# A change to a kernel

A Trainium2 kernel in raw Bass. Each change is traced through the code before it is run; then its result is given, and at the end why.

## The inputs

From the reference program:

~~~python
kernel_name = 'mk_gps_d2_gnn_r16_a771d1'
~~~

The reference program's inputs, by name, type and shape:

~~~text
x: float32 [625, 1024]
src: int32 [20000]
dst: int32 [20000]
edge_type_8: int32 [20000]
L0_gnn_weight: float32 [8, 1024, 1024]
L0_gnn_root: float32 [1024, 1024]
L0_gnn_bias: float32 [1024]
L0_gnn_w_gate: float32 [2048, 1024]
L0_gnn_b_gate: float32 [1024]
L0_mix_Wq: float32 [1024, 1024]
L0_mix_bq: float32 [1024]
L0_mix_Wk: float32 [1024, 1024]
L0_mix_bk: float32 [1024]
L0_mix_Wv: float32 [1024, 1024]
L0_mix_bv: float32 [1024]
L0_mix_Wo: float32 [1024, 1024]
L0_mix_bo: float32 [1024]
L0_ffn_q_nw: float32 [255, 1024]
L0_ffn_q_nb: float32 [255]
L0_ffn_q_w1: float32 [256, 1024, 16]
L0_ffn_q_b1: float32 [256, 16]
L0_ffn_q_w2: float32 [256, 16, 1024]
L0_ffn_q_b2: float32 [256, 1024]
L0_ffn_k_nw: float32 [255, 1024]
L0_ffn_k_nb: float32 [255]
L0_ffn_k_w1: float32 [256, 1024, 16]
L0_ffn_k_b1: float32 [256, 16]
L0_ffn_k_w2: float32 [256, 16, 1024]
L0_ffn_k_b2: float32 [256, 1024]
L0_ffn_v_nw: float32 [255, 1024]
L0_ffn_v_nb: float32 [255]
L0_ffn_v_w1: float32 [256, 1024, 16]
L0_ffn_v_b1: float32 [256, 16]
L0_ffn_v_w2: float32 [256, 16, 1024]
L0_ffn_v_b2: float32 [256, 1024]
L0_ffn_f_nw: float32 [255, 1024]
L0_ffn_f_nb: float32 [255]
L0_ffn_f_w1: float32 [256, 1024, 16]
L0_ffn_f_b1: float32 [256, 16]
L0_ffn_f_w2: float32 [256, 16, 1024]
L0_ffn_f_b2: float32 [256, 1024]
L1_gnn_W: float32 [1024, 1024]
L1_gnn_b: float32 [1024]
L1_mix_Wq: float32 [1024, 1024]
L1_mix_bq: float32 [1024]
L1_mix_Wk: float32 [1024, 1024]
L1_mix_bk: float32 [1024]
L1_mix_Wv: float32 [1024, 1024]
L1_mix_bv: float32 [1024]
L1_mix_Wo: float32 [1024, 1024]
L1_mix_bo: float32 [1024]
L1_ffn_index_b: int32 [128]
L1_ffn_index_t: int32 [128]
L1_ffn_sw1: float32 [512, 1024]
L1_ffn_sb1: float32 [512]
L1_ffn_sw2: float32 [512, 1024]
L1_ffn_sb2: float32 [512]
L1_ffn_sw3: float32 [1024, 512]
L1_ffn_sb3: float32 [1024]
L1_ffn_s_ln_g: float32 [512]
L1_ffn_s_ln_b: float32 [512]
L1_ffn_sg_w: float32 [1, 1024]
L1_ffn_sg_b: float32 [1]
L1_ffn_eg_w: float32 [8, 1024]
L1_ffn_eg_b: float32 [8]
L1_ffn_exp_bias: float32 [8]
L1_ffn_ew1: float32 [8, 512, 1024]
L1_ffn_eb1: float32 [8, 512]
L1_ffn_ew2: float32 [8, 512, 1024]
L1_ffn_eb2: float32 [8, 512]
L1_ffn_ew3: float32 [8, 1024, 512]
L1_ffn_eb3: float32 [8, 1024]
L1_ffn_sel_ln_g: float32 [512]
L1_ffn_sel_ln_b: float32 [512]
~~~

## The kernel

This version passes the check below. Parts that the changes do not touch are left out, as marked.

~~~python
from contextlib import ExitStack
import numpy as np
import concourse.bass as bass
from concourse import mybir
F32 = mybir.dt.float32
BF16 = mybir.dt.bfloat16
F32R = mybir.dt.float32r
I32 = mybir.dt.int32
U32 = mybir.dt.uint32
U16 = mybir.dt.uint16
F16 = mybir.dt.float16
ALU = mybir.AluOpType
ACT = mybir.ActivationFunctionType
AX_X = mybir.AxisListType.X
N = 625
T = 125
NT = N // T
HC = 313
NC2 = 2 * HC
D = 1024
P = 128
KC = D // P
R = 8
E = 20000
E_P = 125
BUCKETS = R * NT
PACK = 2 * P
HEAD = 64
LEAVES = 256
LEAF_W = 16
# ... lines 31 to 35 left out
RUNS = {"q": [(0, 9), (9, STEPS)], "k": [(0, STEPS)], "v": [(0, STEPS)], "f": [(0, STEPS)]}
# ... lines 37 to 41 left out
RING = 8
PAIRS = 4
PACKS = (E + BUCKETS * (PACK - 1)) // PACK
PACKS += PACKS % 2
HEADS = 16
# ... lines 47 to 51 left out
COLS = {}
_at = 0
for _name, _n in [("gnn0_b", 8), ("gate_b", 8), ("mix0_bq", 8), ("mix0_bo", 8),
                  ("q_nb", 2), ("k_nb", 2), ("v_nb", 2), ("f_nb", 2),
                  ("q_b1", GROUPS), ("k_b1", GROUPS), ("v_b1", GROUPS), ("f_b1", GROUPS),
                  ("row_leaf", GROUPS), ("rights", 2),
                  ("gnn1_b", 8), ("mix1_bq", 8), ("mix1_bo", 8),
                  ("sb1", 4), ("sb2", 4), ("sb3", 8), ("ln_g", 4), ("ln_b", 4)]:
# ... lines 60 to 68 left out
    return [(f"order_{f}", 1), (f"sorted_{f}", 1), (f"plan_{f}", 1)]
# ... lines 70 to 83 stand in the diff
    at = BESIDE.index((name, m))
    return range(at * PACKS // len(BESIDE), (at + 1) * PACKS // len(BESIDE))
AT, SLOT, JOB = {}, [], {}
def _job(name, i, slot):
    AT[name, i] = len(SLOT)
# ... lines 89 to 95 stand in the diff
                  + [("nodes_q0", 1), ("nodes_q1", 1), ("nodes_k0", 1), ("leaves_q", 2), ("nodes_k1", 1)]
# ... lines 97 to 104 left out
                  + [(f"ln2_in{_t}", 1) for _t in range(NT)] + [("x_turn", NT), ("agg_l1", 8), ("rowsum", 1)]
                  + [("ln2_back", NT), ("gcn", 8)] + mix_jobs(1)
# ... lines 107 to 113 stand in the diff
            _job(_name, _i, BESIDE.index((_name, _i)) % 2)
            _next = 1 + BESIDE.index((_name, _i)) % 2
# ... lines 116 to 118 left out
        if (_name, _i) in (("gate_x", 1), ("rel0", 1)):
# ... lines 120 to 128 left out
    for part, (first, last) in enumerate(RUNS[f]):
# ... lines 130 to 142 left out
class Count:
# ... lines 144 to 147 left out
    def next(self, by=1):
        self.n += by
        return self.now()
# ... lines 151 to 158 left out
    def leave(self, turns_left, per):
# ... lines 160 to 166 stand in the diff
    ctx = ExitStack()
    with ctx:
# ... lines 169 to 172 left out
        def rounded_view(name, of, n, skip=0):
            return nc.alloc_sbuf_tensor_at(name, [P, n], F32R, offset=at_byte[of] + 4 * skip)
        def sem(name):
            return ctx.enter_context(nc.semaphore(name))
        x_dram, res_dram, xn_dram = (nc.dram_tensor(n, (P, KC, NC2), F32).ap()
# ... lines 178 to 180 left out
        big = sb("big", [P, 7, 5120])
        ring = [sb(f"ring{i}", [P, 1024]) for i in range(RING)]
        asum_wide = sb("asum", [P, NT * NC2 + 2])
        asum = asum_wide[:, 0:NT * NC2].rearrange("p (t n) -> p t n", t=NT)
        tmp_a = sb("tmp_a", [P, 1024])
        tmp_b = sb("tmp_b", [P, 1024])
        mu = sb("mu", [P, NC2])
        rstd = sb("rstd", [P, NC2])
        ident = sb("ident", [P, P])
        ones = sb("ones", [P, P])
# ... lines 191 to 195 left out
        iota_n = sb("iota_n", [P, NC2])
        shifted = sb("shifted", [P, 2 * 2 * KC])
# ... lines 198 to 203 left out
        X, XN, B2, B3, B4, B5, B6 = (feat(i) for i in range(7))
        RES, NORMED = (X, XN), (XN, X)
        assert E == E_P * chunks
        packs = PACKS
        slots = 2 * packs
        area = big[:, 4:7, :].rearrange("p a n -> p (a n)")
# ... lines 210 to 216 stand in the diff
        place_i = area[0:E_P, 13120:13120 + chunks].bitcast(I32)
        edge_i = area[0:E_P, 13280:13280 + 3 * chunks].bitcast(I32).rearrange("p (a c) -> p a c", a=3)
# ... lines 219 to 221 left out
        before_b, in_part, in_all, packs_b, ends_b, first_b, packs_bi = (
            area[0:E_P, 14720 + BUCKETS * i:14720 + BUCKETS * (i + 1)] for i in range(7))
# ... lines 224 to 229 stand in the diff
        dst_hot = [asum_flat[:, 736 + NC2 * u:736 + NC2 * (u + 1)].bitcast(BF16).rearrange(
            "p (c n) -> p c n", c=2) for u in range(2)]
        pack_out = [asum_flat[0:T, 1990 + HC * u:1990 + HC * (u + 1)].bitcast(BF16) for u in range(2)]
        iota_h = asum_flat[:, 2616:2616 + HC].bitcast(F16)
# ... lines 234 to 240 left out
        def blocks_of(part):
# ... lines 242 to 257 stand in the diff
                return dense_slot[(5, m) if m < 5 else (2, m - 5)]
# ... lines 259 to 262 left out
        mean_parts = parts_view("mean", 0, 1)
# ... lines 264 to 297 left out
        def halves(ap):
            return ap.rearrange("p (h c) -> p h c", h=2)
# ... lines 300 to 303 left out
        product_ready = sem("product_ready")
        psum_free = [sem(f"psum_free{i}") for i in range(PAIRS)]
# ... lines 306 to 314 left out
        xn_rows_spilled = sem("xn_rows_spilled")
# ... lines 316 to 325 left out
        blank_ready = sem("blank_ready")
# ... lines 327 to 345 stand in the diff
        counts_back = sem("counts_back")
# ... lines 347 to 370 left out
        rows_free = sem("rows_free")
        rows_in = sem("rows_in")
        front_rows_in = sem("front_rows_in")
# ... lines 374 to 386 left out
        shared = sb("hid_plan_heads", [P, 1024])
# ... lines 388 to 394 stand in the diff
        leaf_i = sb("leaf_i", [P, 4, NT], I32)
# ... lines 396 to 446 left out
        ln_scale = [turns_ln[0:T, 28 + u:29 + u] for u in range(2)]
# ... lines 448 to 457 stand in the diff
# ... lines 458 to 478 left out
        moe_loads = [(eb_flat, eb12), (sel_gb, sel_rows), (eb3_sb, eb3)]
        def await_taken(eng, n):
            for s in range(PAIRS):
                if uses(n, s):
                    eng.wait_ge(psum_free[s], uses(n, s))
        def await_one(eng, n):
            eng.wait_ge(psum_free[SLOT[n]], uses(n, SLOT[n]) + 1)
# ... lines 486 to 545 left out
        def _(pool):
# ... lines 547 to 558 left out
            pool.dma_start(xn_rows_dram, rows_of_slot(2)).then_inc(xn_rows_spilled, 16)
            pool.wait_ge(places_ready, 1)
            for c in range(chunks):
                pool.indirect_dma_start(
# ... lines 563 to 585 stand in the diff
# ... lines 586 to 624 left out
            def heads_rest(hp):
                pool.wait_ge(heads_high, hp + 1)
                pool.tensor_tensor(blocks_of(heads_parts[1])[:, hp, :], B2[:, hp, :],
                                   blocks_of(heads_parts[0])[:, hp, :].bitcast(F32),
                                   ALU.subtract).then_inc(heads_low, 1)
# ... lines 630 to 694 left out
            await_taken(pool, JOB["turn_q"] + NT)
            rows_back_in("v", order_i[:, 3, :])
            await_taken(pool, JOB["scores"] + NT)
            pool.dma_start(tab, tree_tab).then_inc(tables_in, 16)
            pool.wait_ge(operands_ready, stage("found_f"))
            gather_b2("f")
            await_one(pool, output_job("f", 12))
            pool.dma_start(B3, x_dram).then_inc(x_back, 16)
# ... lines 703 to 717 stand in the diff
            pool.wait_ge(product_ready, AT["o1", KC - 1] + 1)
            for dst, src in pick_loads:
# ... lines 720 to 726 stand in the diff
        def _(pe):
# ... lines 728 to 730 left out
            def mm(o, lhsT, rhs, start, stop, inc=None):
                ins = pe.matmul(o, lhsT, rhs, start=start, stop=stop)
                if inc is not None:
                    ins.then_inc(inc, 1)
                elif held[0]:
                    ins.then_inc(pieces_used, held[0])
                    held[0] = 0
                return ins
            def begin(n=None):
                n = job.n if n is None else n
                if uses(n, SLOT[n]):
                    pe.wait_ge(psum_free[SLOT[n]], job.before(n))
                return ps[SLOT[n]]
            def taken_all():
                await_taken(pe, job.n)
# ... lines 746 to 750 left out
            def feature_major(lhs_rhs, between=()):
# ... lines 752 to 759 stand in the diff
                           product_ready if (k, h) == (last, 1) else None)
                job.next()
# ... lines 762 to 768 stand in the diff
                        ins = pe.matmul(acc[0:T, 512 * h:512 * h + HC], src_hot[n % 3][:, c, :],
                                        dst_hot[n % 2][:, c, HC * h:HC * (h + 1)], start=c == 0,
                                        stop=c == 1)
                ins.then_inc(product_ready, 1)
                job.next()
# ... lines 774 to 777 left out
            def split_rows(high, parts, wait, of_input=None, between=()):
# ... lines 779 to 781 left out
# ... lines 782 to 789 stand in the diff
# ... lines 790 to 804 left out
            def dense_rows(name, m, parts, of_input=None, between=()):
                split_rows(high_of(name, m), parts, lambda: weights_parted(name, m), of_input, between)
# ... lines 807 to 834 left out
            def weight_block(act, n_out=8, name=None):
                for m in range(n_out):
                    weight_rows(act, packs_beside(name, m))
# ... lines 838 to 891 left out
            def mix(layer):
                keys, values = k_tok[layer], v_tok[layer]
# ... lines 894 to 939 stand in the diff
# ... lines 940 to 1192 left out
            acc = begin()
# ... lines 1194 to 1200 stand in the diff
                   product_ready if h else None)
# ... lines 1202 to 1253 left out
        def _(act):
            told = Count()
            def out_taken(j):
                await_one(act, j)
            def out_ready_at(j):
                act.wait_ge(product_ready, j + 1)
                return ps[SLOT[j]]
# ... lines 1261 to 1280 left out
            def narrow(x):
                return halves(x[:, 0:NC2])
            def mix_tokens(layer):
# ... lines 1284 to 1293 left out
                for t in range(NT):
# ... lines 1295 to 1303 stand in the diff
                else:
                    for m in range(3):
# ... lines 1306 to 1350 stand in the diff
                at = dense_first + KC * DENSE.index(name) + m
                act.wait_ge(piece_in[at % RING], 16 * (at // RING + 1))
                if name == "gcn" and m >= 2:
                    act.wait_ge(product_ready, AT["gcn", m - 2] + 1)
# ... lines 1355 to 1361 left out
            def take_packs(name, m):
                for n in packs_beside(name, m):
                    j = AT["pack", n]
                    p = out_ready_at(j)
                    if n >= 2:
                        act.wait_ge(pack_added, n - 1)
                    act.activation(halves(pack_out[n % 2]), halves(p[0:T, :])[:, :, 0:HC],
                                   ACT.Copy).then_inc(psum_free[SLOT[j]], 1)
# ... lines 1370 to 1420 left out
            def take_block(name, m, dst, bias):
                j = AT[name, m]
                act.activation(halves(dst[:, m, :]), halves(out_ready_at(j)[:])[:, :, 0:HC], ACT.Identity,
                               bias=col[:, COLS[bias] + m:COLS[bias] + m + 1]).then_inc(psum_free[SLOT[j]], 1)
            await_taken(act, JOB["ln0_back4"] + 1)
            act.dma_start(xn_dram, XN).then_inc(xn_spilled, 16)
# ... lines 1427 to 1454 stand in the diff
                if m >= 2:
# ... lines 1456 to 1459 left out
                act.activation(high_slot[m % 2], ring[m][:], ACT.Copy).then_inc(high_ready, 1)
# ... lines 1461 to 1471 left out
            for r in range(R):
                for m in range(2):
                    weights_high(r, m)
                for m in range(KC):
                    p = out_ready_at(AT[f"agg{r}", m])
                    act.activation(halves(mean_high[:, m, :]), halves(p[:])[:, :, 0:HC],
                                   ACT.Copy).then_inc(sums_high, 1)
                if r == 0:
                    act.wait_ge(counts_stored, 16)
                    act.wait_ge(counts_added, 1)
                    for t in range(NT):
                        act.activation(x_high[:, t, :], tok(3)[:, t, :], ACT.Copy).then_inc(x_high_ready, 1)
                if r + 1 < R:
# ... lines 1485 to 1490 stand in the diff
                    weights_high(r, m)
                if r == 0:
                    act.wait_ge(heavy_x_in, 16)
                    act.activation(x_heavy_round, x_heavy, ACT.Copy).then_inc(heavy_x_ready, 1)
# ... lines 1495 to 1591 left out
        def _(v):
            job = Count()
            heard = Count()
            def product(rows=P):
                v.wait_ge(product_ready, job.now() + 1)
                p = pair(job.n, rows)
                job.next()
                return p
# ... lines 1600 to 1604 left out
            def freed():
                return psum_free[SLOT[job.n - 1]]
            def scalar_done():
                v.wait_ge(from_scalar, heard.next())
            def bias(name, k=0):
                return col[:, COLS[name] + k:COLS[name] + k + 1]
# ... lines 1611 to 1677 left out
            def turned_rest(j, t, had):
# ... lines 1679 to 1681 left out
# ... lines 1682 to 1688 stand in the diff
                v.drain()
                v.scalar_tensor_tensor(bias_rows[layer], bias_raw[layer], ident[0:2, 1:2],
                                       bias_high[layer].bitcast(F32), ALU.mult, ALU.subtract
                                       ).then_inc(bias_ready, 1)
# ... lines 1693 to 1696 left out
            def front_rest(name, m):
                v.wait_ge(front_high, FRONT_ORDER.index((name, m)) + 1)
                v.tensor_tensor(low_slot[m], ring[m][:], high_of(name, m).bitcast(F32),
                                ALU.subtract).then_inc(front_low, 1)
            def xn_rest(k):
                v.wait_ge(front_x_high, k + 1)
                v.tensor_tensor(mean_low[:, k, :], XN[:, k, :], mean_high[:, k, :].bitcast(F32),
                                ALU.subtract).then_inc(front_x_low, 1)
# ... lines 1705 to 1749 left out
            def mix_keys(layer):
# ... lines 1751 to 1764 left out
                else:
# ... lines 1766 to 1779 stand in the diff
                assert job.n == JOB[f"q{layer}_{m}"]
# ... lines 1781 to 1812 stand in the diff
# ... lines 1813 to 2023 left out
# ... lines 2024 to 2051 stand in the diff
                    return
                if n >= 2:
                    v.wait_ge(product_ready, AT["pack", n - 2] + 1)
                else:
# ... lines 2056 to 2061 stand in the diff
                for n in packs_beside(name, m):
                    b = v.value_load(pack_bucket[:, n:n + 1], min_val=0, max_val=BUCKETS - 1)
                    acc = counts[:, bass.ds(b * NC2, NC2)]
# ... lines 2065 to 2096 stand in the diff
            def add_counts(r):
                ins = v.tensor_tensor(all_counts, all_counts, counts[:, r * NT * NC2:(r + 1) * NT * NC2], ALU.add)
                if r == 1:
                    ins.then_inc(counts_added, 1)
# ... lines 2101 to 2320 left out
            await_taken(v, JOB["x_turn"] + NT)
            for m in range(KC):
                v.scalar_tensor_tensor(halves(rstd[:]), halves(mu[:]), bias("gnn1_b", m),
                                       product(), ALU.mult, ALU.add).then_inc(freed(), 1)
                v.drain()
# ... lines 2326 to 2331 stand in the diff
# ... lines 2332 to 2465 left out
def by_output(w):
    k, n = w.shape
    return w.reshape(k // P, P, n // P, P).transpose(2, 1, 0, 3).reshape(n // P, P, k)
# ... lines 2469 to 2475 left out
    first = by_output(w1.transpose(1, 0, 2).reshape(D, LEAVES * LEAF_W))
# ... lines 2477 to 2499 left out
def kernel(**a):
    import ml_dtypes
    import concourse.bacc as bacc
# ... lines 2503 to 2509 stand in the diff
        nw = a[f"L0_ffn_{f}_nw"]
        pieces.append(by_output(np.concatenate([nw, np.zeros((1, D), nw.dtype)], 0).T))
    tree_w = np.concatenate([tree_pieces(a[f"L0_ffn_{f}_w1"], a[f"L0_ffn_{f}_w2"]) for f in "qkvf"], 0)
# ... lines 2513 to 2524 left out
    wts = np.concatenate(pieces, 0)
# ... lines 2526 to 2538 left out
    cols = np.concatenate([tables[n] for n in COLS], 1)
    xT = np.concatenate([a["x"].T, np.zeros((D, NC2 - N), a["x"].dtype)], 1)
    xT = xT.reshape(KC, P, NC2).transpose(1, 0, 2)
    n_edges = a["src"].shape[0]
    chunks = n_edges // E_P
    edges = np.stack([a[n].reshape(E_P, chunks) for n in ("src", "dst", "edge_type_8")], 1)
    mix_rows = np.stack([np.concatenate([a[f"L{i}_mix_bk"], a[f"L{i}_mix_bv"]]) for i in range(2)])
    mix_rows = np.stack([mix_rows, mix_rows], 1)
    gate = np.concatenate([a["L1_ffn_sg_w"], a["L1_ffn_eg_w"]], 0)
    gate_cols = gate.T.reshape(KC, P, 9).transpose(1, 0, 2).reshape(P, 9 * KC)
    gate_rows = np.broadcast_to(np.concatenate(
        [a["L1_ffn_sg_b"], a["L1_ffn_eg_b"], a["L1_ffn_exp_bias"]]), (P, 17))
    eb12 = np.concatenate([a["L1_ffn_eb1"], a["L1_ffn_eb2"]], 1).reshape(1, -1)
# ... lines 2552 to 2554 left out
    tree = tree_matrix().reshape(2, P, LEAVES).transpose(1, 0, 2).astype(ml_dtypes.bfloat16)
    b2 = {f"b2_{f}": a[f"L0_ffn_{f}_b2"] for f in "qkvf"}
# ... lines 2557 to 2563 stand in the diff
    arrays = {k: np.ascontiguousarray(v) for k, v in arrays.items()}
# ... lines 2565 to 2569 left out
    first = 8 + 8 * R + 16 + 32 + 6
# ... lines 2571 to 2575 left out
~~~

## The check

Each version is built for the chip and then run in the instruction-level simulator with its race detector on. The run must end, and the outputs must be finite and agree with the reference within bounds. A version can fail by a data race, a semaphore race, a deadlock, NaN or inf, wrong values, a read of memory that it has not written, or a refusal by the build. The simulator fills memory that was never written with NaN and refuses most reads of bytes that still belong to an earlier tile.

## Change 1, to the kernel above

~~~diff
--- before.py
+++ after.py
@@ -70,14 +70,17 @@
 def step_jobs(f, part):
     first, last = RUNS[f][part]
     return [(f"steps_{f}{part}", 2 * (last - first))]
+ROOTS = 5
 def mix_jobs(layer):
-    jobs = [(f"k{layer}", 5), (f"v{layer}", 5), (f"ksum{layer}", 1), (f"kv{layer}", 8), (f"kcol{layer}", 1)]
-    for m in range(KC + 2):
+    jobs = [(f"k{layer}", 5), (f"v{layer}", 5), (f"kv{layer}", 8), (f"kcol{layer}", 1)]
+    for m in range(KC + 1):
         jobs += [(f"q{layer}_{m}", 1)] if m < KC else []
-        jobs += [(f"norm{layer}_{m - 1}", 1)] if 1 <= m <= KC else []
-        jobs += [(f"apply{layer}_{m - 2}", 2)] if m >= 2 else []
+        jobs += [("root", 0)] if (layer, m) == (0, KC) else []
+        jobs += [(f"norm{layer}_{m - 1}", 1), (f"apply{layer}_{m - 1}", 1)] if m else []
+    jobs += [("root", m) for m in range(1, ROOTS)] if layer == 0 else []
     return jobs + [(f"o{layer}", 8)]
-BESIDE = [("o0", m) for m in range(8)] + [("root", m) for m in range(8)]
+BESIDE = [("o0", m) for m in range(8)] + [("root", m) for m in range(ROOTS, 8)]
+SHARE = 4
 def packs_beside(name, m):
     if (name, m) not in BESIDE:
         return range(0)
@@ -89,7 +92,7 @@
     JOB.setdefault(name, len(SLOT))
     SLOT.append(slot)
 _next = 0
-for _name, _n in ([(f"ln0_back{_t}", 1) for _t in range(NT)] + [("gate_x", 8)] + mix_jobs(0) + [("root", 8)]
+for _name, _n in ([(f"ln0_back{_t}", 1) for _t in range(NT)] + [("gate_x", 8)] + mix_jobs(0) + [("root", m) for m in range(ROOTS, 8)]
                   + [(f"{k}{r}", n) for r in range(R) for k, n in (("cnt", 1), ("agg", 8), ("rel", 8))]
                   + [("gate", 8)]
                   + norm_jobs("ln1")
@@ -107,7 +110,7 @@
                   + norm_jobs("ln3") + [("shared", 8), ("sh_sums", 1), ("gather", 1), ("sh_squares", 1),
                      ("moe_sel", 1), ("so", 8), ("onehotT", 1), ("eb3", 1), ("hit", 1), ("coef", 1),
                      ("exp", 4 * EXPERTS), ("scat", 8)]):
-    for _i in range(_n):
+    for _i in [_n] if _name == "root" else range(_n):
         if packs_beside(_name, _i):
             for _p in packs_beside(_name, _i):
                 _job("pack", _p, 2 + _p % 2)
@@ -160,7 +163,7 @@
         self.turn = 0
         self.rounds = 0
         self.n += turns_left * per
-def gps_kernel(nc, x_tok, xT, wts, tree_w, tree_b2, tree_tab, edges, cols, mix_rows, head_rows, tree, ident_rows, gate_cols, gate_rows, eb12, eb3,
+def gps_kernel(nc, x_tok, xT, wts, tree_w, tree_b2, tree_tab, edges, cols, mix_rows, tree, ident_rows, gate_cols, gate_rows, eb12, eb3,
                sel_rows, idx_rows, idx_cols, out, chunks, n_pieces):
     piece_total = sum(n_pieces.values()) + 4 * 2 * STEPS
     dense_first = n_pieces["first"] + n_pieces["nodes_f"] + 4 * 2 * STEPS
@@ -210,7 +213,6 @@
         counts = area[0:T, 0:BUCKETS * HC].bitcast(U16)
         hot_flat = area[0:E_P, 0:BUCKETS * chunks]
         run_flat = area[0:E_P, 6400:6400 + BUCKETS * chunks]
-        passed_packs = area[0:1, 2048:2048 + packs * BUCKETS].rearrange("p (k b) -> p k b", k=packs)
         in_bucket = hot_flat.rearrange("p (b c) -> p b c", b=BUCKETS)
         place = run_flat.rearrange("p (b c) -> p b c", b=BUCKETS)
         records = area[0:E_P, 12800:12800 + 2 * chunks].rearrange("p (c a) -> p c a", a=2)
@@ -224,6 +226,7 @@
         pack_f = area[0:1, 15000:15000 + packs]
         pack_bucket = area[0:1, 15120:15120 + packs].bitcast(I32)
         asum_flat = asum_wide[:, 0:NT * NC2]
+        passed_packs = asum_flat[0:1, 0:packs // 2 * BUCKETS].rearrange("p (k b) -> p k b", b=BUCKETS)
         sorted_rec = asum_flat[:, 0:2 * slots].rearrange("p (c a) -> p c a", a=2)
         src_hot = [asum_flat[:, at:at + T].bitcast(BF16).rearrange("p (c j) -> p c j", c=2)
                    for at in (480, 480 + T, 2930)]
@@ -242,16 +245,18 @@
             return part[:, 0:KC * NC2].rearrange("p (k n) -> p k n", k=KC)
         high_slot = [rounded_view(f"high_{t}", t, 1024)[:] for t in ("tmp_a", "tmp_b")]
         dense_slot = {(b, i): rounded_view(f"dense_{b}_{i}", "big", 1024, 5120 * b + 1024 * i)[:]
-                      for b in (2, 3, 5) for i in range(5)}
+                      for b in (2, 5) for i in range(5)}
         front_slot = [rounded_view(f"front_{i}", "big", 1024, 5120 * 4 + at)[:] for i, at in enumerate(
-            [6400 + 1024 * i for i in range(6)] + [13280, 0, 1024, 2048])]
+            [6400 + 1024 * i for i in range(6)] + [13280, 1024, 2048])]
         def high_of(name, m):
             if name == "k0":
-                return front_slot[m if m < 6 else (6, 7)[m - 6]]
+                return front_slot[m] if m < 7 else dense_slot[2, 4]
             if name == "v0":
-                return front_slot[8 + m if m < 2 else m - 2]
+                return front_slot[7 + m if m < 2 else m - 2]
             if name == "q0":
-                return high_slot[1] if m == 0 else dense_slot[3, m % 5]
+                return high_slot[0] if m == 0 else dense_slot[2, (m - 1) % 5]
+            if name == "root" and m < ROOTS:
+                return dense_slot[2, 2 + m % 3]
             if name in ("gcn", "root"):
                 return high_slot[m % 2]
             if name == "k1":
@@ -327,19 +332,19 @@
         blank_stored = sem("blank_stored")
         in_part_ready = sem("in_part_ready")
         places_ready = sem("places_ready")
+        buckets_ready = sem("buckets_ready")
         records_stored = sem("records_stored")
         records_in = sem("records_in")
         onehots_ready = sem("onehots_ready")
         pack_added = sem("pack_added")
         gate_spilled = sem("gate_spilled")
-        res_spilled = sem("res_spilled")
+        mix_stored = [sem(f"mix_stored{i}") for i in range(2)]
         xn_spilled = sem("xn_spilled")
         heads_in = sem("heads_in")
         rel_ready = sem("rel_ready")
         sums_high = sem("sums_high")
         counts_done = sem("counts_done")
         high_ready = sem("high_ready")
-        heads_normed = sem("heads_normed")
         sources_ready = sem("sources_ready")
         counts_stored = sem("counts_stored")
         counts_added = sem("counts_added")
@@ -388,7 +393,6 @@
         hid = shared[:, 0:4 * T].rearrange("p (a t) -> p a t", a=4)
         plan = shared[0:1, 512:512 + 8 * STEPS].bitcast(I32).rearrange("p (f a s) -> p f a s", f=4, a=2)
         order_i = shared[:, 808:828].bitcast(I32).rearrange("p (f t) -> p f t", f=4)
-        head_of = shared[0:HEADS, :]
         x_heavy = shared[0:HEAVY, :]
         x_heavy_round = rounded_view("x_heavy_round", "hid_plan_heads", D)[0:HEAVY, :]
         rank_i = sb("rank_i", [P, 4, NT], I32)
@@ -448,10 +452,11 @@
         ln_var = [turns_ln[0:T, 30 + u:31 + u] for u in range(2)]
         stats = small[:, 80:86]
         aggr = small[:, 86:88]
-        head_sums = [big[:, 6, 3040:4080], asum_wide[:, 0:1040]]
-        bd = [s[:, 0:KC * P].rearrange("p (h c) -> p h c", h=KC) for s in head_sums]
-        key_sum = [s[:, KC * P:].rearrange("p (h c) -> p h c", h=KC) for s in head_sums]
-        head_norm = [mu[0:2, :], rstd[0:2, :]]
+        head_sums = [big[:, 6, 3040:4064], asum_wide[:, 0:1024]]
+        bd = [s.rearrange("p (h c) -> p h c", h=KC) for s in head_sums]
+        key_sum = tmp_b[:, 0:KC * P].rearrange("p (h c) -> p h c", h=KC)
+        head_norm = [mu, rstd]
+        HEADS_OF = (B3, B2)
         k_tok, v_tok = (tok(2), tok(3)), (tok(3), tok(4))
         probs = big[0:T, 4, 0:NT * NC2].rearrange("p (t n) -> p t n", t=NT)
         probsT = big[0:T, 2, 0:NT * NC2].rearrange("p (t n) -> p t n", t=NT)
@@ -563,23 +568,23 @@
                     rec_dram, bass.IndirectOffsetOnAxis(ap=place_i[:, c:c + 1].bitcast(U32), axis=0),
                     records[:, c, :], None).then_inc(records_stored, 16)
             pool.wait_ge(records_stored, 16 * chunks)
+            pool.wait_ge(buckets_ready, 1)
             pool.dma_start(sorted_rec.rearrange("p c a -> p (c a)"),
                            rec_dram.rearrange("(p c) a -> p (c a)", p=P)).then_inc(records_in, 16)
             pool.wait_ge(records_in, 16)
             for name, m in BESIDE:
                 for n in packs_beside(name, m):
+                    if n % SHARE == SHARE - 1:
+                        continue
                     if n >= 3:
                         pool.wait_ge(product_ready, AT["pack", n - 3] + 1)
                     for c in range(2):
                         ins = pool.tensor_scalar(src_hot[n % 3][:, c, :], iota_n[:, 0:T],
                                                  sorted_rec[:, 2 * n + c, 0:1], None, ALU.is_equal)
                     ins.then_inc(sources_ready, 1)
-                if (name, m) == ("root", 1):
-                    await_taken(pool, AT["o0", KC - 1] + 1)
-                    pool.dma_start(res_dram, B3).then_inc(res_spilled, 16)
-                if (name, m) == ("root", 4):
+                if (name, m) == ("root", ROOTS):
                     pool.wait_ge(xn_rows_spilled, 16)
-                    pool.wait_ge(res_spilled, 16)
+                    pool.wait_ge(product_ready, AT["o0", KC - 1] + 1)
                     pool.dma_start(rows_of_slot(3), xn_rows_dram).then_inc(xn_rows_back, 16)
             pool.wait_ge(pack_added, packs)
             pool.iota(heavy_id, [[1, NT]], base=1, channel_multiplier=R * NT,
@@ -703,15 +708,14 @@
             store_rows("f")
             rows_back_in("f", rank_i[:, 3, :])
             pool.dma_start(bias_raw[1], mix_rows[1]).then_inc(rows_in, 16)
-            pool.dma_start(head_of, head_rows).then_inc(rows_in, 16)
             at = LOW_BY_POOL.index(("q1", AHEAD))
             for name, m in LOW_BY_POOL[:at]:
                 weights_low(name, m)
             for m in range(KC):
                 weights_low(*IN_TURN[m + AHEAD])
-                if m >= 3:
-                    heads_rest(m - 3)
-            for hp in range(KC - 3, KC):
+                if m >= 2:
+                    heads_rest(m - 2)
+            for hp in range(KC - 2, KC):
                 heads_rest(hp)
             for name, m in IN_TURN[KC + AHEAD:2 * KC + AHEAD]:
                 weights_low(name, m)
@@ -720,7 +724,7 @@
                 pool.dma_start(dst, src).then_inc(picks_in, 16)
             for name, m in IN_TURN[2 * KC + AHEAD:]:
                 weights_low(name, m)
-            pool.wait_ge(rows_free, 2)
+            pool.wait_ge(rows_free, 1)
             for dst, src in moe_loads:
                 pool.dma_start(dst, src).then_inc(rows_in, 16)
         @block.tensor
@@ -752,8 +756,8 @@
                 acc = begin(job.n + len(between))
                 last = len(lhs_rhs) - 1
                 for k, (lhsT, rhs) in enumerate(lhs_rhs):
-                    if k < len(between):
-                        count_pack(between[k])
+                    for n in between[len(between) * k // KC:len(between) * (k + 1) // KC]:
+                        count_pack(n)
                     for h in range(2):
                         mm(acc[0:lhsT.free_size(), 512 * h:512 * h + HC], lhsT,
                            rhs[:, HC * h:HC * (h + 1)], k == 0, k == last,
@@ -762,7 +766,7 @@
             def count_pack(n):
                 assert job.n == AT["pack", n]
                 pe.wait_ge(onehots_ready, n + 1)
-                pe.wait_ge(sources_ready, n + 1)
+                pe.wait_ge(sources_ready, n + 1 - (n + 1) // SHARE)
                 acc = begin()
                 for c in range(2):
                     for h in range(2):
@@ -782,8 +786,8 @@
                 wait()
                 acc = begin(job.n + len(between))
                 for k in range(KC):
-                    if k < len(between):
-                        count_pack(between[k])
+                    for n in between[len(between) * k // KC:len(between) * (k + 1) // KC]:
+                        count_pack(n)
                     if of_input is not None:
                         of_input(min(k + 1, KC - 1))
                     for w, part in ((high, 0), (high, 1), (low, 0)):
@@ -894,46 +898,41 @@
                 for bias, name in enumerate("kv"):
                     dense_tokens(f"{name}{layer}", layer, bias)
                 taken_all()
-                pe.wait_ge(rows_in if layer else front_rows_in, 32)
-                acc = begin()
-                for t in range(NT):
-                    for h in range(2):
-                        mm(acc[0:1, 512 * h:512 * h + 512], ones[0:T, 0:1], keys[:, t, 512 * h:512 * h + 512],
-                           t == 0, t == NT - 1, product_ready if (t, h) == (NT - 1, 1) else None)
-                job.next()
                 for hp in range(KC):
                     acc = begin()
                     for t in range(NT):
                         mm(acc[:, 0:P], keys[:, t, P * hp:P * (hp + 1)], values[:, t, P * hp:P * (hp + 1)],
                            t == 0, t == NT - 1, product_ready if t == NT - 1 else None)
                     job.next()
-                await_one(pe, JOB[f"ksum{layer}"])
                 acc = begin()
                 for hp in range(KC):
-                    mm(acc[:, 2 * hp:2 * hp + 2], tmp_a[0:1, P * hp:P * (hp + 1)], ones[0:1, 0:2], True, True,
-                       product_ready if hp == KC - 1 else None)
+                    for t in range(NT):
+                        mm(acc[:, 2 * hp:2 * hp + 2], keys[:, t, P * hp:P * (hp + 1)], ones[0:T, 0:2],
+                           t == 0, t == NT - 1, product_ready if (hp, t) == (KC - 1, NT - 1) else None)
                 job.next()
-                for m in range(KC + 2):
+                for m in range(KC + 1):
                     if m < KC:
                         dense_rows(f"q{layer}", m, normed_parts if layer else mean_parts)
-                    if 1 <= m <= KC:
+                    elif layer == 0:
+                        dense_rows("root", 0, mean_parts)
+                    if m:
+                        hp = m - 1
+                        await_one(pe, JOB[f"kv{layer}"] + hp)
                         await_one(pe, JOB[f"kcol{layer}"])
-                        await_one(pe, JOB[f"q{layer}_{m - 1}"])
-                        feature_major([(key_sum[layer][:, m - 1, :], B2[:, m - 1, :])])
-                    if m >= 2:
-                        hp = m - 2
-                        pe.wait_ge(heads_normed, KC * layer + hp + 1)
-                        feature_major([(head_of[0:2, 0:P], head_norm[hp % 2])])
-                        await_one(pe, JOB[f"kv{layer}"] + hp)
-                        feature_major([(bd[layer][:, hp, :], B2[:, hp, :])])
-                taken_all()
+                        await_one(pe, JOB[f"q{layer}_{hp}"])
+                        feature_major([(key_sum[:, hp, :], HEADS_OF[layer][:, hp, :])])
+                        feature_major([(bd[layer][:, hp, :], HEADS_OF[layer][:, hp, :])])
                 if layer == 0:
-                    weight_block(B2, name="o0")
+                    for m in range(1, ROOTS):
+                        dense_rows("root", m, mean_parts)
+                await_one(pe, JOB[f"apply{layer}_{KC - 1}"])
+                if layer == 0:
+                    weight_block(B3, name="o0")
                 else:
                     for m in range(KC):
                         dense_rows("o1", m, heads_parts, None if m else lambda k: pe.wait_ge(heads_low, k + 1))
             mix(0)
-            for m in range(KC):
+            for m in range(ROOTS, KC):
                 dense_rows("root", m, mean_parts, between=packs_beside("root", m))
             taken_all()
             pe.wait_ge(xn_rows_back, 16)
@@ -1194,7 +1193,7 @@
             pe.transpose(acc[0:EXPERTS, 0:P], onehot, ident[:]).then_inc(product_ready, 1)
             job.next()
             await_one(pe, JOB["onehotT"])
-            pe.wait_ge(rows_in, 32 + 16 * len(moe_loads))
+            pe.wait_ge(rows_in, 16 + 16 * len(moe_loads))
             acc = begin()
             for h in range(2):
                 mm(acc[:, 512 * h:512 * h + 512], onehotT, eb3_sb[:, 512 * h:512 * h + 512], True, True,
@@ -1295,9 +1294,6 @@
                     j = JOB[f"v{layer}"] + t
                     act.activation(v_tok[layer][:, t, :], out_ready_at(j)[0:T, :],
                                    ACT.Copy).then_inc(psum_free[SLOT[j]], 1)
-                j = JOB[f"ksum{layer}"]
-                out_taken(JOB[f"k{layer}"] + NT - 1)
-                act.activation(tmp_a[0:1, :], out_ready_at(j)[0:1, :], ACT.Copy).then_inc(psum_free[SLOT[j]], 1)
                 if layer:
                     for m in range(AHEAD):
                         weights_rounded("q1", m)
@@ -1306,45 +1302,44 @@
                         front_rounded("q0", m)
             def mix_query(layer, m):
                 low_exp(JOB[f"q{layer}_{m}"], narrow, 0,
-                        JOB[f"q{layer}_{m - 1}"] if m else JOB[f"kcol{layer}"],
+                        JOB[f"q{layer}_{m - 1}"] if m else JOB[f"k{layer}"] + NT - 1,
                         bias=shifted[:, 2 * KC * layer + m:2 * KC * layer + m + 1])
-            def mix_apply(layer, hp):
-                j = JOB[f"apply{layer}_{hp}"]
-                p = out_ready_at(j)
-                out_taken(JOB[f"apply{layer}_{hp - 1}"] + 1 if hp else JOB[f"k{layer}"] + NT - 1)
-                act.activation(narrow(tmp_b), halves(p[:])[:, :, 0:HC],
-                               ACT.Copy).then_inc(psum_free[SLOT[j]], 1)
             def mix_heads(layer):
-                for m in range(KC + 2):
+                for m in range(KC + 1):
                     if m < KC:
-                        take_packs(f"q{layer}_{m}", 0)
                         mix_query(layer, m)
                         if layer:
                             weights_rounded(*IN_TURN[m + AHEAD])
-                        elif m + 3 < KC:
-                            front_rounded("q0", m + 3)
-                    if m >= 3 and layer:
-                        heads_rounded(m - 3)
-                    if m >= 2:
-                        mix_apply(layer, m - 2)
+                        else:
+                            front_rounded(*("q0", m + 3) if m + 3 < KC else ("root", m + 3 - KC))
+                    if m >= 2 and layer:
+                        heads_rounded(m - 2)
             def heads_rounded(hp):
-                out_taken(JOB[f"apply1_{hp}"] + 1)
+                out_taken(JOB[f"apply1_{hp}"])
                 act.activation(blocks_of(heads_parts[0])[:, hp, :], B2[:, hp, :],
                                ACT.Copy).then_inc(heads_high, 1)
             def front_rounded(name, m):
-                at = KC * {"k0": 1, "v0": 2, "q0": 3, "root": 5}[name] + m
+                at = KC * {"k0": 1, "v0": 2, "q0": 3, "root": 4 if m < ROOTS else 5}[name] + m
                 act.wait_ge(piece_in[at % RING], 16 * (at // RING + 1))
-                if name == "k0" and m == 7:
+                if (name, m) == ("k0", 7):
+                    act.wait_ge(xn_rows_spilled, 16)
+                if (name, m) == ("v0", 0):
                     act.wait_ge(bias_ready, 1)
                 if (name, m) == ("q0", 0):
-                    out_taken(JOB["k0"] + 3)
+                    out_taken(JOB["k0"] + NT - 1)
                 if (name, m) == ("q0", 1):
-                    act.wait_ge(product_ready, JOB["kv0"] + KC)
+                    act.wait_ge(product_ready, JOB["kcol0"] + 1)
                 if name == "q0" and m >= 6:
                     act.wait_ge(product_ready, JOB[f"q0_{m - 5}"] + 1)
-                if name == "root" and m < 2:
-                    out_taken(JOB["apply0_7"] + 1)
-                if name == "root" and m >= 2:
+                if name == "root" and m < 3:
+                    act.wait_ge(product_ready, JOB[f"q0_{m + 3}"] + 1)
+                elif name == "root" and m < ROOTS:
+                    act.wait_ge(product_ready, AT["root", m - 3] + 1)
+                elif (name, m) == ("root", ROOTS):
+                    act.wait_ge(product_ready, JOB["norm0_7"] + 1)
+                elif (name, m) == ("root", ROOTS + 1):
+                    out_taken(JOB["q0_7"])
+                elif name == "root":
                     act.wait_ge(product_ready, AT["root", m - 2] + 1)
                 act.activation(high_of(name, m), ring[m][:], ACT.Copy).then_inc(front_high, 1)
             def weights_rounded(name, m):
@@ -1427,28 +1422,35 @@
             for k in range(KC):
                 act.activation(mean_high[:, k, :], XN[:, k, :], ACT.Copy).then_inc(front_x_high, 1)
             for m in range(KC):
-                if m == 6:
-                    act.wait_ge(rows_free, 1)
+                if m == 5:
+                    act.wait_ge(places_ready, 1)
                     act.dma_start(bias_raw[0], mix_rows[0]).then_inc(front_rows_in, 16)
-                    act.dma_start(head_of, head_rows).then_inc(front_rows_in, 16)
-                    for k in range(4):
-                        front_rounded("k0", k)
+                for k in {5: range(3), 6: range(3, 6), 7: range(6, 7)}.get(m, ()):
+                    front_rounded("k0", k)
                 take_block("gate_x", m, B3, "gate_b")
-            for k in range(4, 7):
-                front_rounded("k0", k)
             await_taken(act, JOB["gate_x"] + KC + 1)
             act.dma_start(gate_dram, B3).then_inc(gate_spilled, 16)
             front_rounded("k0", 7)
             mix_tokens(0)
             mix_heads(0)
+            for m in range(ROOTS):
+                if m + 3 < ROOTS:
+                    front_rounded("root", m + 3)
+                take_block("root", m, B2, "gnn0_b")
+            def store_mixed(m):
+                await_one(act, AT["o0", m])
+                act.dma_start(res_dram[:, m, :], head_norm[m % 2][:]).then_inc(mix_stored[m % 2], 16)
             for m in range(KC):
                 take_packs("o0", m)
+                if m:
+                    store_mixed(m - 1)
                 if m in (5, 6):
-                    front_rounded("root", m - 5)
-            for m in range(KC):
+                    front_rounded("root", m)
+            for m in range(ROOTS, KC):
                 take_packs("root", m)
-                if m + 2 < KC:
-                    front_rounded("root", m + 2)
+                if m == ROOTS:
+                    store_mixed(KC - 1)
+                    front_rounded("root", KC - 1)
                 take_block("root", m, B2, "gnn0_b")
             def weights_high(r, m):
                 act.wait_ge(piece_in[m], 16 * ((6 * KC + KC * r) // RING + 1))
@@ -1485,6 +1487,8 @@
                     relation_counts(r + 1)
                 else:
                     act.wait_ge(counts_done, 1)
+                    for stored in mix_stored:
+                        act.wait_ge(stored, 16 * KC // 2)
                     act.dma_start(B4, res_dram).then_inc(res_back, 16)
                     act.dma_start(B5, gate_dram).then_inc(gate_back, 16)
                 for m in range(2, KC):
@@ -1682,7 +1686,7 @@
                 v.tensor_tensor(low, halves(ps[SLOT[j]][:])[:, :, 0:4 * T].rearrange("p h (k n) -> p h k n", k=4),
                                 high.bitcast(F32), ALU.subtract).then_inc(psum_free[SLOT[j]], 1)
             def part_bias(layer):
-                v.wait_ge(rows_in if layer else front_rows_in, 32)
+                v.wait_ge(rows_in if layer else front_rows_in, 16)
                 v.tensor_copy(bias_high[layer], bias_raw[layer])
                 v.tensor_tensor(bias_signs[layer], ident[0:2, 1:2].broadcast_to([2, P]),
                                 ident[0:2, 0:1].broadcast_to([2, P]), ALU.subtract)
@@ -1766,14 +1770,16 @@
                     for m in range(4, KC):
                         front_rest("v0", m)
             def mix_sums(layer):
-                job.next(NT + 1)
+                job.next(NT)
                 for hp in range(KC):
                     p = wide()
                     v.tensor_copy(bd[layer][0:HEAD, hp, 0:HEAD], p[0:HEAD, 0:HEAD])
                     v.tensor_copy(bd[layer][HEAD:P, hp, HEAD:P], p[HEAD:P, HEAD:P]).then_inc(freed(), 1)
                 sums = wide()[:, 0:2 * KC].rearrange("p (h c) -> p h c", c=2)
-                v.tensor_copy(key_sum[layer][0:HEAD, :, 0], sums[0:HEAD, :, 0])
-                v.tensor_copy(key_sum[layer][HEAD:P, :, 1], sums[HEAD:P, :, 1]).then_inc(freed(), 1)
+                for first, last in ((0, HEAD), (HEAD, P)):
+                    ins = v.tensor_copy(key_sum[first:last, :, first:last],
+                                        sums[first:last, :, 0:1].broadcast_to([HEAD, KC, HEAD]))
+                ins.then_inc(freed(), 1)
                 if layer:
                     end_parts(heads_parts)
             def mix_query(layer, m):
@@ -1781,32 +1787,32 @@
                 p = product()
                 scalar_done()
                 at = KC * (2 * layer + 1) + m
-                v.scalar_tensor_tensor(halves(B2[:, m, :]), p, shifted[:, at:at + 1],
+                v.scalar_tensor_tensor(halves(HEADS_OF[layer][:, m, :]), p, shifted[:, at:at + 1],
                                        halves(tmp_a[:, 0:NC2]), ALU.add, ALU.max).then_inc(freed(), 1)
             def mix_norm(layer, hp):
                 of = head_norm[hp % 2]
-                v.tensor_scalar(halves(of), product(2), 1e-6, None,
+                v.tensor_scalar(halves(of[:]), product(), 1e-6, None,
                                 ALU.max if layer == 0 else ALU.add).then_inc(freed(), 1)
                 v.drain()
-                v.reciprocal(of, of).then_inc(heads_normed, 1)
+                v.reciprocal(of[:], of[:])
+                v.drain()
             def mix_apply(layer, hp):
                 assert job.n == JOB[f"apply{layer}_{hp}"]
-                await_one(v, job.n)
-                job.next()
-                v.tensor_tensor(halves(B2[:, hp, :]), product(), halves(tmp_b[:, 0:NC2]),
+                v.tensor_tensor(halves(HEADS_OF[layer][:, hp, :]), product(), halves(head_norm[hp % 2][:]),
                                 ALU.mult).then_inc(freed(), 1)
             def mix_heads(layer):
-                for m in range(KC + 2):
+                for m in range(KC + 1):
                     if m < KC:
                         mix_query(layer, m)
-                        if layer == 0 and m + 2 < KC:
-                            front_rest("q0", m + 2)
-                        if layer == 0 and m < 4:
-                            v.memset(area[0:T, 3130 * m:3130 * (m + 1)], 0.0)
-                    if 1 <= m <= KC:
+                        if layer == 0:
+                            front_rest(*("q0", m + 2) if m + 2 < KC else ("root", m + 2 - KC))
+                    elif layer == 0:
+                        job.next()
+                    if m:
                         mix_norm(layer, m - 1)
-                    if m >= 2:
-                        mix_apply(layer, m - 2)
+                        mix_apply(layer, m - 1)
+                    if layer == 0 and m < 4:
+                        v.memset(area[0:T, 3130 * m:3130 * (m + 1)], 0.0)
             def route_signs(f, nt):
                 assert job.n == JOB[f"nodes_{f}{nt}"]
                 v.tensor_scalar(halves(signs[f][:, nt, :]), product(), bias(f"{f}_nb", nt), 0.0, ALU.add,
@@ -2024,28 +2030,31 @@
             v.scalar_tensor_tensor(place_f, place_f, float(slots), bucket_f, ALU.mult, ALU.add)
             v.drain()
             v.tensor_copy(place_i, place_f).then_inc(places_ready, 1)
-            v.tensor_tensor(passed_packs, ends_b[0:1, :].unsqueeze(1).broadcast_to([1, packs, BUCKETS]),
-                            iota_n[0:1, 0:packs].unsqueeze(2).broadcast_to([1, packs, BUCKETS]), ALU.is_le)
-            v.drain()
-            v.tensor_reduce(pack_f, passed_packs, AX_X, ALU.add)
-            v.drain()
-            v.tensor_scalar(pack_f, pack_f, float(BUCKETS - 1), None, ALU.min)
-            v.drain()
-            v.tensor_copy(pack_bucket, pack_f).then_inc(rows_free, 1)
-            for m in range(6):
+            for m in range(3):
+                front_rest("k0", m)
+            part_bias(0)
+            for m in range(3, 7):
                 front_rest("k0", m)
             end_parts(mean_parts)
             v.wait_ge(product_ready, AT["gate_x", KC - 1] + 1)
             v.wait_ge(xn_spilled, 16)
-            for k in range(4):
+            for k in range(KC):
                 xn_rest(k)
-            front_rest("k0", 6)
-            for k in range(4, KC):
-                xn_rest(k)
-            part_bias(0)
             front_rest("k0", 7)
             v.wait_ge(blank_stored, 16)
             v.tensor_copy(iota_h, iota_n[:])
+            v.drain()
+            half = packs // 2
+            for first in (0, half):
+                of_packs = [1, half, BUCKETS]
+                v.tensor_tensor(passed_packs, ends_b[0:1, :].unsqueeze(1).broadcast_to(of_packs),
+                                iota_n[0:1, first:first + half].unsqueeze(2).broadcast_to(of_packs), ALU.is_le)
+                v.drain()
+                v.tensor_reduce(pack_f[:, first:first + half], passed_packs, AX_X, ALU.add)
+                v.drain()
+            v.tensor_scalar(pack_f, pack_f, float(BUCKETS - 1), None, ALU.min)
+            v.drain()
+            v.tensor_copy(pack_bucket, pack_f).then_inc(buckets_ready, 1)
             v.drain()
             def pack_onehots(n):
                 if n >= packs:
@@ -2056,6 +2065,8 @@
                     v.wait_ge(records_in, 16)
                 for c in range(2):
                     rec = sorted_rec[:, 2 * n + c, :]
+                    if n % SHARE == SHARE - 1:
+                        v.tensor_scalar(src_hot[n % 3][:, c, :], iota_h[:, 0:T], rec[:, 0:1], None, ALU.is_equal)
                     ins = v.tensor_scalar(dst_hot[n % 2][:, c, :], iota_h, rec[:, 1:2], None, ALU.is_equal)
                 ins.then_inc(onehots_ready, 1)
             def add_packs(name, m):
@@ -2065,32 +2076,41 @@
                     j = AT["pack", n]
                     pack_onehots(n + 2)
                     v.wait_ge(psum_free[SLOT[j]], uses(j, SLOT[j]) + 1)
+                    if n:
+                        v.wait_ge(pack_added, n)
                     v.tensor_tensor(acc, acc, pack_out[n % 2], ALU.add).then_inc(pack_added, 1)
-                    v.drain()
                     job.next()
             job.n = JOB["k0"]
             v.wait_ge(xn_rows_spilled, 16)
             mix_keys(0)
             await_taken(v, JOB["v0"] + NT)
             v.memset(head_sums[0], 0.0)
+            v.memset(tmp_b[:], 0.0)
             front_rest("q0", 0)
             v.drain()
             mix_sums(0)
             front_rest("q0", 1)
             mix_heads(0)
+            for m in range(2, ROOTS):
+                front_rest("root", m)
+            job.next(ROOTS - 1)
             pack_onehots(0)
             pack_onehots(1)
             for m in range(KC):
                 add_packs("o0", m)
-                v.tensor_scalar(halves(B3[:, m, :]), product(), bias("mix0_bo", m), None,
+                if m >= 2:
+                    v.wait_ge(mix_stored[m % 2], 16 * (m // 2))
+                v.tensor_scalar(halves(head_norm[m % 2][:]), product(), bias("mix0_bo", m), None,
                                 ALU.add).then_inc(freed(), 1)
                 if m in (5, 6):
-                    front_rest("root", m - 5)
-            for m in range(KC):
+                    front_rest("root", m)
+            for m in range(ROOTS, KC):
                 add_packs("root", m)
                 job.next()
-                if m + 2 < KC:
-                    front_rest("root", m + 2)
+                if m == ROOTS:
+                    front_rest("root", KC - 1)
+            for stored in mix_stored:
+                v.wait_ge(stored, 16 * KC // 2)
             assert job.n == JOB["cnt0"]
             v.tensor_copy(rel_round[:, NT * NC2:], iota_n[0:T, 0:2])
             v.tensor_copy(ones_round, ones[:])
@@ -2326,6 +2346,9 @@
                 v.tensor_tensor(RES[1][:, m, :], RES[1][:, m, :], rstd[:], ALU.add)
                 v.drain()
             mix_keys(1)
+            v.drain()
+            v.memset(tmp_b[:], 0.0)
+            v.drain()
             mix_sums(1)
             mix_heads(1)
             for m in range(KC):
@@ -2503,7 +2526,9 @@
     from concourse.bass_utils import run_bass_kernel_spmd
     a = {k: np.asarray(v) for k, v in a.items()}
     pieces = [by_output(a["L0_gnn_w_gate"][D:]), by_row(a["L0_mix_Wk"]), by_row(a["L0_mix_Wv"]),
-              by_output(a["L0_mix_Wq"]), by_output(a["L0_mix_Wo"]), by_output(a["L0_gnn_root"])]
+              by_output(a["L0_mix_Wq"])]
+    root = by_output(a["L0_gnn_root"])
+    pieces += [root[:ROOTS], by_output(a["L0_mix_Wo"]), root[ROOTS:]]
     pieces += [by_output(a["L0_gnn_weight"][r]) for r in range(R)]
     pieces.append(by_output(a["L0_gnn_w_gate"][:D]))
     for f in "qkvf":
@@ -2557,7 +2582,7 @@
     x_rows = np.zeros((P, NT, D), a["x"].dtype)
     x_rows[:T] = a["x"].reshape(NT, T, D).transpose(1, 0, 2)
     arrays = dict(x_rows=x_rows, xT=xT, wts=wts, tree_w=tree_w, **b2, tree_tab=tree_tables(), edges=edges, cols=cols, mix_rows=mix_rows,
-                  head_rows=np.repeat(np.eye(HEADS, dtype=np.float32), HEAD, axis=1), tree=tree,
+                  tree=tree,
                   ident=np.eye(P, dtype=np.float32), gate_cols=gate_cols, gate_rows=gate_rows,
                   eb12=eb12, eb3=a["L1_ffn_eb3"], sel_rows=sel_rows, idx_rows=idx_rows,
                   idx_cols=idx_cols)
~~~

### Trace

1. The hunks, in order.
- `mix_jobs`: drops ksum, makes apply one job, moves root 0..4 (`ROOTS = 5`) into the mix; BESIDE shrinks from 16 to 11 entries.
- `passed_packs` moves from `area` to `asum_flat`, in two halves.
- Slots: `dense_slot` loses block 3; `front_slot` has 9 entries; `high_of` is remapped.
- Semaphores: adds `buckets_ready`, `mix_stored[2]`; drops `res_spilled`, `heads_normed`.
- `head_of` is dropped; `key_sum` moves to `tmp_b` [P,8,128]; `head_norm` is mu/rstd whole; `HEADS_OF = (B3, B2)`.
- Pool: waits `buckets_ready`, skips every fourth pack, loses the `res_dram` store; `rows_free` wait goes 2 to 1.
- PE: kcol comes from keys against ones; `between` is spread.
- ACT: front order, `store_mixed`. DVE: bucket work later, `mix_sums`, `mix_heads`, o0 into head_norm.
- Host: piece order, `head_rows` gone.

2. Job order against consumers. `mix_jobs(0)`: k 5, v 5, kv 8, kcol 1, then m=0: q0; m=1: q1, norm0, apply0; m=8: root0, norm7, apply7; then root1..4, o0. PE: m=0 dense q0; m=8 dense root 0, key_sum product, bd product. The same. DVE: `job.next(NT)` skips v; 8 wide, 1 wide; m=8 `job.next()` skips root 0, then norm, apply; then `job.next(ROOTS - 1)` skips four. For layer 1 no root. Counts agree.

3. Piece order. Host: gate, Wk, Wv, Wq, root[:5], Wo, root[5:]. Index of root m<5 is 8*4+m = 32..36; o0 is 37..44; root 5 is 45 = 8*5+5. `at = KC*5+m` gives 45. Ring slots: root m<5 is 32+m mod 8 = m; root 5 is 45 mod 8 = 5. `ring[m]` fits. o0 m sits in slot (5+m)%8; the o0 path `weight_rows` takes pieces in stream order on unseen lines. Ring reuse depends on `front_low`/PE consumption in omitted lines (`pieces_used`).

4. Front indices. `FRONT_ORDER` is left out. `front_rest` waits on `FRONT_ORDER.index((name, m)) + 1`, so ACT issue order must equal it. ACT order: k0, v0, q0, root 0..7 in sequence: root m+3-KC for m=5,6,7 gives 0,1,2; m=0,1 gives 3,4; o0 m=5,6 gives 5,6; root 7 at m=ROOTS. Monotone, as before.
DVE order: k0 0..6, 7; v0 0..7; q0 0, 1, 2..7, root 0, 1 (m=6,7), then 2,3,4, 5,6,7. Monotone.

5. Does ACT's order deadlock with DVE? ACT (q0,0) waits `out_taken(JOB["k0"]+NT-1)`, freed by DVE's mix_keys. (q0,1) waits `product_ready >= kcol0+1`. In `mix_tokens(0)` the tail rounds q0 0..2 (`for m in range(3)`). kcol0 on PE needs keys and values, then psum pairs; kv is drained by DVE `mix_sums`, after `front_rest("q0", 0)`. q0,0 precedes q0,1. Fine.
Root m=0 waits for `q0_3` product; m<3 gives q0_3,q0_4,q0_5: slots dense 2,2+m%3 = 2,3,4, held by q0 m with (m-1)%5 = 2,3,4, i.e. m=3,4,5. Correct. q0 m=6,7 use 0,1, waiting q0_1, q0_2: correct. Root 3,4 reuse 2,3 after root 0,1 products. Root 5 uses high_slot[1] = tmp_b, after norm0_7 reads key_sum. Root 6 uses tmp_a after `out_taken(q0_7)`. Correct.

6. Is issuing root 3 on ACT reachable? ACT: after the mix_heads loop, m=0: `front_rounded("root",3)` waits root 0's product. PE root 0 needs root 0 low, done by DVE at m=6. Good. Root 5 at o0 m=5, root 6 at m=6; DVE `front_rest` follows o0 5. Good.

7. q0 m=0 now in high_slot[0] = tmp_a. DVE mix_keys uses tmp_a as k's exponent scratch, freed when k4 is taken. Then ACT `mix_query(0,0)` writes tmp_a through `low_exp(..., narrow, 0, prev)`, waiting on the q0_0 product, after PE read the weights; DVE's `front_rest("q0",0)` precedes the PE low product. Closed.

8. tmp_b: `v.memset(tmp_b[:], 0.0)` after mix_keys(0). tmp_b may be k exponent scratch at odd t; the DVE itself consumed those, and `await_taken(v, JOB["v0"] + NT)` waits for those reads before the memset. q0 0 is in tmp_a, so no clash. ACT's writes to tmp_b: v tokens go to v_tok; none. For layer 1, ACT's tmp_b writer is likewise taken by DVE before, and a `v.drain()` stands between mix_keys(1) and the memset. mix_apply's tmp_b write is gone. After the memset a `front_rest` and drain precede `mix_sums`. The copies into key_sum release kcol; PE awaits kcol. Layer 1 waits same. Does layer 1's k1/q1 weight slot use `high_slot`? `high_of` for k1 is dense_slot[(5,m)..(2,m-5)]. With IN_TURN, unseen entries.

9. Values: key_sum[p, hp, c] equals the ksum for p in the block of c, so key_sum.T @ q gives the denominator on 64 rows each. `p` sums[0:HEAD,:,0:1] broadcast to [64,8,64] fits. The first copy's completion before the increment: same engine, in order. The ksum accumulation: start at t=0 into columns 2hp, closed at t=4 before the next hp begins; start clears the bank's bits, leaving finished data. Correct. `ones[0:T, 0:2]` is used as fp32 with keys; dtype pairing of keys and ones was already in the removed ksum.

10. mu/rstd use at layer 0. Do LN0 users of mu/rstd end earlier? o0 writes head_norm[m%2]; PE no longer reads it. DVE apply reads, then the next norm writes: apply hp reads of[hp%2], norm hp+2 writes it, with norm hp+1's drains between. o0 m=0 writes mu after apply6 read, with norm 7's drains between. Pad columns: halves covers all 626. Store: m>=2 waits `16*(m//2)` on mix_stored[m%2]: m=2 waits 16. ACT stores m=0 at iteration m=1 after `await_one(AT o0 0)`. DVE at m=2 waits; ACT at m=2 does take_packs(o0,2) first, then store 1. Store 0 issued at m=1. For m=3, store 1 issued at ACT m=2 after take_packs(o0,2). Fine. Last store m=7 at root 5 after its packs. Each has 4 stores, 64 = 16*8//2. One semaphore per slot, DVE waits between. ACT's packs at root 5 need `pack_added`, DVE gives. Good. Dram layout [:, m, :] matches B4's load.

11. B3 as heads of layer 0. gate_x was in B3; `act.dma_start(gate_dram, B3)` reads it. DVE writes B3 in `mix_query(0,0)`. Does DVE wait for `gate_spilled`? Earlier DVE first wrote B3 at o0; k_tok[0] = tok(2), v_tok[0] = tok(3). Values sit in tok(3), read by PE for kv; ACT writes v to tok(3), after some gate_spilled wait (elided lines 1284-1293). DVE writes B3 m=0 after the q0_0 product, which PE issues after kv, in order. So ordered. And `feat(3)`=B4 if X,XN,B2..: feat(i) indices 0..6 make B2 index 2, B3 index 3. Consistent.
B2 = index 2 holds keys tok(2) and dense_slot(2,·): q0 m=1 waits kcol0, the last key reader. Root output B2 by ACT's take_block root m=0: writes B2[:,0,:] = columns 0..625 of block 2, while dense slots (2,2..4) occupy columns 2048..5119. feat width is KC*626 = 5008. Root m writes 626m..626m+625. Root 0 writes 0..625: slot (2,0), holding q0 m=6, whose product is done. Root 1: 626..1251, slots 0,1 (q0 7): done. Root 2: 1252..1877. Root 3: 1878..2503, touching slot 2, which root 3 itself used: its product is done; is slot 2 later used? Root 3 is 3%3=0, slot 2; nothing after. Root 4: 2504..3129, slots 2 and 3: slot 3 is root 4's own, done. ACT take of root 1 waits its product; fine. But root 2's slot 4 (4096..5119) is only hit by roots 6,7. And DVE's `front_rest` reads precede PE. Closed.

12. `rows_of_slot(3)` reload now overwrites B3; Pool waits `product_ready >= o0_7+1`, PE's last heads reader. Good. The x_rows in slot 2 spill precedes k0 7's dense_slot[2,4]: ACT waits `xn_rows_spilled`. Good.

13. `front_slot` offsets within area: 6400..12543, 13280..14303, 1024, 2048..3071. Old v0 0 was at 13280; k0 6 now is 13280. edge_i sits at 13280..13759, place_i at 13120..13279. ACT waits places_ready before k0. `run_flat` 6400..12799 (place) is read before places_ready. v0 0 and 1 at 1024..3071 lie in hot_flat, also finished. ends_b at 14720+640 = 14880..15039 with BUCKETS=40: in order before_b 14720, in_part 14760, ... ends_b i=4: 14880. front 13280+1024=14304 < 14720. head_sums[0] starts at 10240+3040 = 13280, to 14303: memset after the v0 wait, k0 6 done. Good. pack_f 15000: packs=(20000+40*255)//256=117, +1 =118; 15000..15117 overlaps first_b (i=5: 14920), packs_bi 14960..14999: none. pack_bucket 15120..15237 <15360. Good.

14. passed_packs: 59*40 = 2360 fp32 in asum_flat (3130 wide). Its users: sorted_rec arrives after `buckets_ready`. Iota_h at 2616..2928 is clear of 0..2359. But `blank_stored` waits the blank's DMA that reads asum. Good. `v.drain` between the halves orders reuse. head_sums[1] is layer 1.
Is `buckets_ready` circular? Pool's records load waits on DVE after `front_rest("k0", 7)`, needing ACT's k0 7, needing xn_rows_spilled, Pool's earlier issue, and gate_x. No loop seen.

15. Source one-hots on DVE for n%4==3. src_hot[n%3] at n=3 reuses n=0's buffer, PE reader. `pack_onehots(n)` waits product of pack n-2, which covers n-3. sorted_rec wait: n<2 waits records_in. Pool writing n=2,4 buffers: waits pack n-3's product; n=4's buffer was n=1's. Count: n=3 needs sources 4-1=3: packs 0,1,2. n=4: 5-1=4. Right. `iota_h` fp16 against fp32 scalar, values ≤625 exact in fp16. src at `iota_h[:,0:T]` fits.
Precision and buffer at 2930: 125 wide to 3055, fine; passed_packs done. src_hot 480..729, dst_hot from 736.

16. `between` spread: 118/11 is 10 or 11 packs over 8 k; slices cover all, `begin(job.n+len)`. Inner count_pack order is ascending. While acc's pair is open, slots 2,3 take packs; o0 slot is index%2. PE's weight group remains unaffected, different pair. The pack PSUM flow: pack n needs psum_free of n-2, from ACT `take_packs`, which waits pack_added n-1. DVE add_packs then o0 product. ACT in o0 m: packs, then store m-1 with await on DVE's o0 m-1, which DVE does before packs m. Good. The next: DVE m>=2 waits mix_stored of m-2, issued by ACT in iteration m-1. Good.
BESIDE index for slot: (o0,m) 0..7, root 5..7 8..10. Non-beside roots get `_next` alternation.

17. `add_packs` drops the drain after the add, and replaces it by `pack_added >= n` before the add. RAW on counts is ordered by the semaphore. The last add against later readers (`add_counts`, `counts_stored`): root's last iteration does `job.next()`, then waits on stored, then `rel_round` copies. Pool waits `pack_added, packs`. The DVE reads counts on unseen lines, likely behind a drain.

18. The memset of counts: `area[0:T, 3130*m ...]` 0..12519 at m=0..3. q0 low and mean parts live elsewhere; v0 0,1 and k0 0..6 slots are in the area, all read by PE before q0_0's product, and DVE at m=0 has consumed that. head_sums[0] 13280 is clear.

19. `rows_in`: formerly mix_rows[1], head_of = 32; now 16; moe then 16+16*3. part_bias layer 1 waits 16. `rows_free` loses its first increment, so wait 1 is the second. `front_rows_in` 16. Consistent. x_heavy is in the shared tile and no longer contends with head_of.
heads_rest(m-2) on Pool waits heads_high hp+1; ACT heads_rounded(m-2) comes after weights_rounded(IN_TURN[m+AHEAD]), matching. ACT's loop is now m<=8, with m=8 giving hp 6; heads_rounded(7) is needed. Formerly the loop ran to m=9 with m-3 up to 6, too, so hp 7 was rounded after it on unseen lines. Same range 0..6. Consistent.

20. Weighing. Most of the moved buffers and counts tested close on printed lines. The riskiest new access is root output into B2 over the dense slots, closed by the root and q0 products. Residual risk lies in the unseen ring and FRONT_ORDER lines and in the tmp_b layer-1 memset. A pass is the forecast.

Verdict before the run: it passes the check (chance of passing: 70 in 100).

### Result

The version passed the check. It also gave the right result on a Trainium2 chip.

## Why change 1 passed

A near version failed with a data race:

~~~text
RaceCondition: Single-core race (core 0)
WRITE(mu) without proper synchronization with prior op READ(mu) that updates mix_stored0 to 64, but this WRITE only waited on mix_stored0 >= 48. The prior op is SDMA packets on HWDGE queue of Activation (qActDynamicHW) engines 0,1,2,3,4,5,6,7,8,9,10,11,12,13,14,15 (#11 on engine 0).
Prior Instruction I-19081 : ACT DMACopy wait:S[psum_free0]>=20 out=[dt.float32@residual_spill_set+3756:[[5008, 128], [1, 626]]] in=[dt.float32@mu_set:[[626, 128], [1, 626]]] queue=qActDynamicHW mode=Copy oob_is_err=True cce_op=AluOpType.bypass single_packet=False ant_dge_precooked=True  update:S[mix_stored0]+=16
[cut]
~~~

From that version to this one:

~~~diff
--- before.py
+++ after.py
@@ -2110,4 +2110,6 @@
                 if m == ROOTS:
                     front_rest("root", KC - 1)
+            for stored in mix_stored:
+                v.wait_ge(stored, 16 * KC // 2)
             assert job.n == JOB["cnt0"]
             v.tensor_copy(rel_round[:, NT * NC2:], iota_n[0:T, 0:2])
@@ -2345,4 +2347,5 @@
                 v.drain()
             mix_keys(1)
+            v.drain()
             v.memset(tmp_b[:], 0.0)
             v.drain()
~~~

The weak spot is the new use of mu and rstd as staging for o0. DVE fills `head_norm[m % 2]` and ACT stores it with a DMA to `res_dram`. Inside the loop `v.wait_ge(mix_stored[m % 2], 16 * (m // 2))` covers reuse only: the last writes, m = 6 (mu) and m = 7 (rstd), wait for 48, three stores each. The fourth store of each buffer is covered on DVE only by `for stored in mix_stored: v.wait_ge(stored, 16 * KC // 2)`, which is 64, placed after the root loop.

The near version lacks that DVE wait. Its message fits exactly: a write to mu waited on `mix_stored0 >= 48`, while the reading DMA raises it to 64. That DMA writes at offset 3756 = 6 × 626, so it is the m = 6 store. The writing instruction is cut; it is likely a later DVE use of mu in left-out lines. ACT's own wait for 64 before `act.dma_start(B4, res_dram)` orders the reload, not DVE.

The rule comes from the message, and the Trainium skill agrees: a DMA has finished only when its full semaphore count has arrived.

The trace in hindsight. The forecast was right. Step 10 came closest: it counted four stores and 64, but never asked who writes mu after o0, so the real risk was only partly closed. Step 20 put the riskiest access in B2 instead.

Step 13, "Old v0 0 was at 13280", is false: before the change v0 0 used `front_slot` index 8, offset 1024, and k0 6 already had 13280. Also in step 13, "ends_b at 14720+640 = 14880..15039" is false: 14720 + 4 × 40 = 14880, and at 40 wide `ends_b` ends at 14919. Step 11, "feat(3)=B4", is false: feat(3) is B3, as its next clause says. Step 15, "n=2,4 buffers: waits pack n-3's product", is false for n = 2, since the wait needs `n >= 3`.

Steps 3, 4, 7, 8, 11, 14, 17 and 19 leaned on left-out lines. The pass settles those doubts for this run.

To carry over. When a compute buffer becomes the source of asynchronous stores, check that its next writer after the loop waits for the final store's full count; the in-loop reuse waits stop one store short for each buffer.
